# A change to a kernel

A Trainium2 kernel in raw Bass. Each change is traced through the code before it is run; then its result is given, and at the end why.

## The inputs

From the reference program:

~~~python
kernel_name = 'mk_decoder_preln_d2_seqx_r8_778fd9'
~~~

The reference program's inputs, by name, type and shape:

~~~text
x: float32 [128, 64, 128]
ctx_1024: float32 [128, 64, 128]
mask_Bx1xS2_bk0: bool [128, 1, 64]
L0_attn_wq: float32 [128, 128]
L0_attn_bq: float32 [128]
L0_attn_wk: float32 [64, 128]
L0_attn_bk: float32 [64]
L0_attn_wv: float32 [64, 128]
L0_attn_bv: float32 [64]
L0_attn_wo: float32 [128, 128]
L0_attn_bo: float32 [128]
L0_attn_ln_g: float32 [128]
L0_attn_ln_b: float32 [128]
L0_xattn_Wq: float32 [128, 128]
L0_xattn_bq: float32 [128]
L0_xattn_Wk: float32 [128, 128]
L0_xattn_bk: float32 [128]
L0_xattn_Wv: float32 [128, 128]
L0_xattn_bv: float32 [128]
L0_xattn_We: float32 [128, 256]
L0_xattn_be: float32 [128]
L0_ffn_gamma: float32 [128]
L0_ffn_beta: float32 [128]
L0_ffn_w_q: float32 [2048, 128]
L0_ffn_keys: float32 [8, 32, 2, 128]
L0_ffn_key_in: float32 [1024, 128]
L0_ffn_key_out: float32 [1024, 128]
L1_attn_q_w: float32 [128, 128]
L1_attn_q_b: float32 [128]
L1_attn_k_w: float32 [128, 128]
L1_attn_k_b: float32 [128]
L1_attn_v_w: float32 [128, 128]
L1_attn_v_b: float32 [128]
L1_attn_o_w: float32 [128, 128]
L1_attn_o_b: float32 [128]
L1_xattn_W_out: float32 [128, 128]
L1_xattn_scale: float32 []
L1_xattn_log_C: float32 []
L1_ffn_router_w: float32 [128, 8]
L1_ffn_up_w: float32 [8, 128, 512]
L1_ffn_down_w: float32 [8, 512, 128]
~~~

## The kernel

This version passes the check below. Parts that the changes do not touch are left out, as marked.

~~~python
from contextlib import ExitStack
import numpy as np
import concourse.bass as bass
from concourse import mybir
P = 128
SEQ = 64
HEADS = 16
DH = P // HEADS
PAIRS = HEADS // 2
SETS = 2
PER_SET = HEADS // SETS
PARTS = 3
# ... lines 13 to 50 left out
    def before(self, n, base=0):
# ... lines 52 to 58 left out
def need(eng, sem, value):
    if isinstance(value, int) and value <= 0:
        return
    eng.wait_ge(sem, value)
# ... lines 63 to 79 left out
def build(nc, x, ctxT, ctx, mask, consts, rows, cols, wq0, wk0, wv0, wo0, xWq, xWk, xWvT, xWeT, wqk, keysT, key_inT,
          key_out, wq1, wk1, wv1, wo1, wout, scal, router, up, down, out):
    NT = x.shape[0] // P
    NG = NT // GROUP
    with ExitStack() as es:
        def sb(name, shape, dt=F32):
            return es.enter_context(nc.sbuf_tensor(name, shape, dt))
        def sem(name):
            return es.enter_context(nc.semaphore(name))
# ... lines 89 to 106 left out
        rs = sb("rstd", [P, NT])
        t64 = sb("t64", [P, 8, NT])
        sc = sb("scalars", [P, 32])
# ... lines 110 to 238 left out
        psG = ps[:, 4:6, :].rearrange("p b (c d) -> p (b c) d", d=P)
        psH = ps[:, 6:8, :].rearrange("p b (c d) -> p (b c) d", d=P)
        psM = bank(6, 0)
        psSim = ps[:, 7, :]
        psU = [ps[:, 2 * n:2 * n + 2, :].rearrange("p b (c d) -> p (b c) d", d=DUO * P) for n in range(RING)]
        psD, psGB = [bank(4 + n, 0, DUO * P) for n in range(2)], bank(6, 0, DUO * P)
        GB = Mk[:, :].rearrange("p (u n) -> p u n", u=2)
        gates_of = t64[:, 0:8, :].rearrange("p n t -> p (n t)")[:, 0:2 * DUO * 2 * MOE].rearrange("p (u t n) -> p u t n", u=2, t=DUO)
        psGT = ps[0:2 * MOE, 7, DUO * P:2 * DUO * P]
        psB = bank(7, 0, DUO * P).rearrange("p (t d) -> p t d", t=DUO)
        cTv = cT[:, :].rearrange("p (t b q) -> p t b q", b=2, q=SEQ)
        cTt = cT[:, :].rearrange("p (t d) -> p t d", d=P)
        xTt = xT_all.rearrange("p (t d) -> p t d", d=P)
        cT_duo = cT[:, :].rearrange("p (t d) -> p t d", d=DUO * P)
        xs_duo = xs[:, :, :].rearrange("p (s t) d -> p s t d", t=DUO)
        xs_g, o_g, xT_g, cT_g = by_group(xs), by_group(o_all), by_group(xTt), by_group(cTt)
        rs_g, mean_g = group_cols(rs[:, :]), group_cols(mv[:, 0, :])
        loaded, ctx_loaded, tables, experts_in, stored = sem("loaded"), sem("ctxT_loaded"), sem("tables_loaded"), sem("experts_loaded"), sem("stored")
        X_PARTS = 4
        x_in = [sem(f"x_part{n}_in") for n in range(X_PARTS)]
        ctx_in = [sem("ctx_tile0_in"), sem("ctx_tile1_in")]
# ... lines 260 to 266 stand in the diff
        s_done, mx_ready, less_max, probs_ready = sem("scores_done"), sem("max_ready"), sem("less_max"), sem("probs_ready")
        turned, turned_ready = sem("probsT_done"), sem("probsT_ready")
        sT_done, tanh_done, pv_done = sem("scoresT_done"), sem("tanh_done"), sem("pv_done")
        rec_ready, o_ready, oT_done, oT_ready = sem("rec_ready"), sem("o_ready"), sem("oT_done"), sem("oT_ready")
        y_done, y_used = sem("y_done"), sem("y_used")
        x_added, x_seen = sem("x_added"), sem("x_seen")
        ln_step, ln_gain, ln_ready, squares_done = sem("ln_step"), sem("ln_gain"), sem("ln_ready"), sem("squares_done")
        o_seen, xT_seen, sim_seen, ln_seen, y_seen, pe_seen = sem("o_seen"), sem("xT_seen"), sem("sim_seen"), sem("ln_seen"), sem("y_seen"), sem("pe_seen")
        e_done, vT_done, e_ready, vT_ready, v_raw, v_ready = (
            sem("e_done"), sem("vT_done"), sem("e_ready"), sem("vT_ready"), sem("v_raw"), sem("v_ready"))
        xs_done, xmx_ready, nmx_ready, p_ready, pT_raw, pT_ready, xo_done, rden_ready, xrec_ready = (
            sem("xscores_done"), sem("xmax_ready"), sem("xnegmax_ready"), sem("xprobs_ready"), sem("xprobsT_raw"),
            sem("xprobsT_ready"), sem("xout_done"), sem("rden_ready"), sem("xrec_ready"))
        bn_done = sem("bn_done")
        xb_ready, sim_done, v8_ready, d_ready, ex_ready = (
            sem("xb_ready"), sem("sim_done"), sem("v8_ready"), sem("d_ready"), sem("ex_ready"))
        t8_ready, z_ready, rz_ready = sem("t8_ready"), sem("z_ready"), sem("rz_ready")
        ee_ready, ep_ready, ww_ready, g_part = sem("ee_ready"), sem("ep_ready"), sem("ww_ready"), sem("g_part")
        cd_ready, cd_seen = sem("cd_ready"), sem("cd_seen")
        h_done, h_ready, hg_ready, m_done = sem("h_done"), sem("h_ready"), sem("hg_ready"), sem("m_done")
        y_used_x, y_used_m = sem("xout_used"), sem("memory_used")
        lg_done, lg_ready, lg_less_max, le_ready = sem("lg_done"), sem("lg_ready"), sem("lg_less_max"), sem("le_ready")
        a_step, a_split, w_step, w_split = sem("a_step"), sem("a_split"), sem("w_step"), sem("w_split")
        d_step, d_split, pick_ready, g_turned, gT_ready, g_ready = sem("d_step"), sem("d_split"), sem("pick_ready"), sem("gates_turned_done"), sem("gates_turned_ready"), sem("gates_taken")
        up_done, hid_ready, h_up_ready, h_split, down_done = (
            sem("up_done"), sem("hidden_ready"), sem("hidden_up_ready"), sem("hidden_split"), sem("down_done"))
        gb_done, gb_ready = sem("gates_spread_done"), sem("gates_spread_ready")
        prod_ready, acc_done, back_done, out_ready = sem("prod_ready"), sem("acc_done"), sem("back_done"), sem("out_ready")
# ... lines 295 to 304 left out
        def _(sp):
            loads = [
# ... lines 307 to 311 left out
                (mask4[:, :], mask), (sc[:, 0:2], scal),
# ... lines 313 to 319 left out
            for dst, src in loads:
                sp.dma_start(dst, src).then_inc(loaded, 16)
# ... lines 322 to 335 left out
            ov = out.rearrange("(t p) d -> p t d", p=P)
            parts = 4
            for n in range(parts):
                a, b = n * NT // parts, (n + 1) * NT // parts
                sp.wait_ge(out_ready, b // DUO)
                sp.dma_start(ov[:, a:b, :], xs[:, a:b, :]).then_inc(stored, 16)
            sp.wait_ge(stored, 16 * parts)
        @block.gpsimd
        def _(pool):
            pool.memset(ones[:, :], 1.0).then_inc(ones_ready, 1)
            own_head = C("own_head").unsqueeze(1).unsqueeze(3).to_broadcast([P, SETS, PER_SET, SEQ])
            def spread(base):
                def seg(T):
                    u = T.u
                    if base == ATTN["cross1"]:
                        pool.wait_ge(aT_ready, T.now(NORM["cross1"]))
                        need(pool, sT_done, T.before(2))
                    else:
                        pool.wait_ge(kc_ready, T.now(base))
                        need(pool, s_done, T.step(SETS, -SETS, base))
                    pool.tensor_tensor(KX[:, u].rearrange("p g (h k) -> p g h k", h=PER_SET),
# ... lines 357 to 364 stand in the diff
                pool.wait_ge(ln_step, T.now())
                pool.sem_inc(ln_seen, 1)
                pool.tensor_tensor(o, o, R("g0").unsqueeze(1).to_broadcast([P, GROUP, P]), ALU.mult).then_inc(ln_gain, 1)
                pool.wait_ge(ln_gain, T.now())
# ... lines 369 to 379 stand in the diff
                best = EX[:, T.u, NS:].rearrange("p (n k) -> p n k", k=TOPK)
                need(pool, t8_ready, T.before(1))
                pool.tensor_tensor(CD.rearrange("p h (i j) -> p h i j", i=TOPK),
                                   best[:, 0:PH].unsqueeze(3).to_broadcast([P, PH, TOPK, TOPK]),
                                   best[:, PH:].unsqueeze(2).to_broadcast([P, PH, TOPK, TOPK]), ALU.mult).then_inc(cd_ready, 1)
            def outer(first, last):
                def seg(T):
                    pool.wait_ge(ex_ready, T.now())
                    for h in range(first, last):
                        a, b = NKEY * h, NKEY * (PH + h)
                        need(pool, ww_ready, T.step(PH, h + 1 - HRING))
                        pool.tensor_tensor(EE[:, h % HRING, :].rearrange("p (i j) -> p i j", i=NKEY),
                                           EX[:, T.u, a:a + NKEY].unsqueeze(2).to_broadcast([P, NKEY, NKEY]),
                                           EX[:, T.u, b:b + NKEY].unsqueeze(1).to_broadcast([P, NKEY, NKEY]),
# ... lines 394 to 403 stand in the diff
            pool.wait_ge(d_step, 1)
            pool.tensor_tensor(d_low[:, :, :, :], down_w, d_up[:, :, :, :].bitcast(F32), ALU.subtract).then_inc(d_split, 1)
        @block.scalar
        def _(act):
            act.wait_ge(loaded, 16 * N_LOADS)
            act.activation(sc[:, 2:3], sc[:, 1:2], ACT.Exp).then_inc(bound_ready, 1)
            act.wait_ge(folds_done, 1)
# ... lines 411 to 419 stand in the diff
                    need(act, projected, T.before(2, projected_base))
                    act.activation(aT[:, T.u, :], psA, ACT.Copy).then_inc(aT_ready, 1)
                return seg
            def exps(base):
                def seg(T):
                    act.wait_ge(less_max, T.step(SETS, SETS, base))
                    act.activation(PQ[:, T.u, :], PQ[:, T.u, :], ACT.Exp).then_inc(probs_ready, 1)
                return seg
            def copy_probsT(base, half):
                def seg(T):
                    act.wait_ge(turned, T.step(2, half + 1, base))
                    if half == 0:
                        need(act, pv_done, T.before(2, base))
                    act.activation(PT[:, T.u, half * 512:half * 512 + 512], psPT[:, half, :], ACT.Copy).then_inc(turned_ready, 1)
                return seg
            def copy_k(base):
                def seg(T):
                    act.wait_ge(k_done, T.now(base))
                    need(act, kx_ready, T.before(2, base))
                    for g in range(SETS):
                        ins = act.activation(KC[:, T.u, g, :], psKc[:, g, :], ACT.Identity, bias=bk_s[:, g:g + 1])
                    ins.then_inc(kc_ready, 1)
                return seg
            def copy_q(base):
                def seg(T):
                    act.wait_ge(q_done, T.now(base))
                    need(act, s_done, T.step(SETS, -SETS, base))
                    for g in range(SETS):
                        for b in range(2):
                            part = slice(SEQ * b, SEQ * b + SEQ)
                            ins = act.activation(QB[part, T.u, g, part], psQ[part, g, :], ACT.Identity, bias=bq_s[part, g:g + 1])
                    ins.then_inc(qb_ready, 1)
                return seg
            def copy_oT(base):
                def seg(T):
                    act.wait_ge(oT_done, T.now(base))
# ... lines 456 to 468 stand in the diff
                for t in range(GROUP):
# ... lines 470 to 482 stand in the diff
                need(act, e_done, T.before(2))
                act.activation(aTg[:, T.u], psAx, ACT.Copy).then_inc(aT_ready, 1)
            def entangle(T):
                u = T.u
                act.wait_ge(e_done, T.now())
                need(act, xs_done, T.before(2))
                act.activation(ent[:, u], psE, ACT.Tanh, bias=sc[:, 12:13]).then_inc(e_ready, 1)
                act.wait_ge(vT_done, T.now())
                need(act, v_raw, T.before(2))
                act.activation(VT[:, u], psVT, ACT.Identity, bias=K("xbv")).then_inc(vT_ready, 1)
            def x_exps(T):
                u = T.u
                act.wait_ge(v_raw, T.now())
                need(act, xo_done, T.before(2))
                act.activation(Vt[:, u], psVx, ACT.Copy).then_inc(v_ready, 1)
                act.wait_ge(nmx_ready, T.now())
                need(act, pT_raw, T.before(2))
                need(act, rden_ready, T.before(2))
                for b in range(2):
                    part = slice(SEQ * b, SEQ * b + SEQ)
                    ins = act.activation(PB[part, u, :, part], SX[part, u], ACT.Exp, scale=XSCALE)
                ins.then_inc(p_ready, 1)
            def copy_pT(T):
                act.wait_ge(pT_raw, T.now())
# ... lines 507 to 518 stand in the diff
                act.activation(xb[:, T.u, :], xTt[:, T.t, :], ACT.Identity, scale=sc[:, 13:14], bias=sc[:, 14:15])\
                    .then_inc(xb_ready, 1)
            def key_exps(T):
                act.wait_ge(d_ready, T.now())
                act.activation(EX[:, T.u, :], EX[:, T.u, :], ACT.Exp).then_inc(ex_ready, 1)
            def shares(first, last):
                def seg(T):
                    act.wait_ge(rz_ready, T.now())
                    for h in range(first, last):
                        act.wait_ge(ee_ready, T.step(PH, h + 1))
                        need(act, ww_ready, T.step(PH, h + 1 - 2))
                        act.activation(psEP[h % 2], EE[:, h % HRING, :], ACT.Copy, scale=RZ[:, T.u, h:h + 1]).then_inc(ep_ready, 1)
                return seg
            def hidden(T):
                act.wait_ge(h_done, T.now())
# ... lines 534 to 545 stand in the diff
                act.wait_ge(sT_done, T.now())
                need(act, pv_done, T.before(2, b2))
                act.activation(PT[:, T.u, :], psST, ACT.Tanh, scale=sc[:, 3:4]).then_inc(tanh_done, 1)
            def bounded_exps(T):
                act.wait_ge(tanh_done, T.now())
                act.activation(PT[:, T.u, :], PT[:, T.u, :], ACT.Exp, scale=sc[:, 2:3], bias=tile_col(mbias[:, :], T))\
                    .then_inc(probs_ready, 1)
            def copy_q_as_is(T):
                act.wait_ge(aT_raw, T.now(NORM["cross1"]))
# ... lines 555 to 561 stand in the diff
            def keep_aT(T):
                act.wait_ge(aT_raw, T.now(NORM["routing"]))
                need(act, lg_done, T.before(2))
                act.activation(cT_g[:, T.t], psAg[T.u], ACT.Copy)
                act.activation(aTg[:, T.u], psAg[T.u], ACT.Copy).then_inc(aT_ready, 1)
            staggered(nc, act, NG, [(1, keep_aT)])
            act.wait_ge(lg_less_max, 1)
            act.activation(le, le, ACT.Exp).then_inc(le_ready, 1)
            act.wait_ge(phase, PHASE["experts"])
            def gelu(T, e):
                n = e % RING
                act.wait_ge(up_done, T.step(MOE, e + 1))
                need(act, h_split, T.step(MOE, e + 1 - RING))
                act.activation(hid[n], psU[n], ACT.Gelu_apprx_tanh).then_inc(hid_ready, 1)
            def upper_half(T, e):
                n = e % RING
                act.wait_ge(hid_ready, T.step(MOE, e + 1))
                need(act, down_done, T.step(MOE, e + 1 - RING))
                act.activation(h_up[:, n], hid[n], ACT.Copy).then_inc(h_up_ready, 1)
            def keep_gates(T, e):
                act.wait_ge(gb_done, T.step(MOE, e + 1))
                need(act, prod_ready, T.step(MOE, e - 1))
# ... lines 584 to 594 left out
        def _(pe):
            pe.wait_ge(loaded, 16 * N_LOADS)
            pe.wait_ge(ones_ready, 1)
            pe.wait_ge(quantised, 1)
            pe.matmul(bank(3, 0, 4), ones[:, :], sc[:, 4:8], start=True, stop=True).then_inc(sums_done, 1)
# ... lines 600 to 721 left out
            def out_project(ready, rbase, base, src, w, shared=None):
                def seg(T):
                    pe.wait_ge(ready, T.now(rbase))
                    need(pe, y_used, T.before(1, base))
                    if shared is not None:
                        sem, n, sbase = shared
                        pe.wait_ge(sem, T.ahead(n, sbase, NT))
                    pe.matmul(psY, src(T.u), w, start=True, stop=True).then_inc(y_done, 1)
# ... lines 730 to 878 left out
            def down_project(T, e):
# ... lines 880 to 883 left out
                pe.matmul(psGB, pick[0:2 * MOE, e:e + 1].to_broadcast([2 * MOE, P]), gT[0:2 * MOE, T.u, :], start=True, stop=True)\
# ... lines 885 to 893 left out
                pe.wait_ge(acc_done, T.step(MOE, MOE))
                pe.wait_ge(gT_ready, T.ahead(2, 0, NT // DUO))
                need(pe, out_ready, T.before(1))
                for t in range(DUO):
                    ins = pe.transpose(psB[:, t, :], acc[:, T.u, t * P:t * P + P], ident)
                ins.then_inc(back_done, 1)
            def ups(e):
                return lambda T: up_project(T, e)
            def downs(e):
                return lambda T: down_project(T, e)
            def between(first, last):
                def seg(T):
                    for e in range(first, last):
                        up_project(T, e)
                        down_project(T, e - RING)
                return seg
            pe.wait_ge(pick_ready, 1)
            pe.wait_ge(w_split, 1)
            pe.wait_ge(d_split, 1)
            staggered(nc, pe, NT // DUO, [(1, ups(0)), (2, downs(MOE - 2)), (1, ups(1)), (2, downs(MOE - 1)), (0, turn_gates),
                                          (1, between(2, 6)), (2, back), (1, between(6, MOE))])
# ... lines 915 to 926 stand in the diff
                dve.tensor_reduce(t64[:, 3, first:last], xs[:, first:last, :], X, ALU.max)
                dve.tensor_reduce(t64[:, 4, first:last], xs[:, first:last, :], X, ALU.min)
                def input_stats(T):
                    dve.bn_stats(st_all[:, T.t + first, :], xs[:, T.t + first, :])
                staggered(nc, dve, last - first, [(0, input_stats)])
            dve.wait_ge(loaded, 16 * N_LOADS)
            quant = ((wq0_s, P * P), (wk0_s, 2 * SEQ * P), (small[:, WV0, :], 2 * SEQ * P),
                     (small[:, WO0, :], P * P))
            for n, (w, count) in enumerate(quant):
                dve.tensor_reduce(sc[:, 4 + n:5 + n], w, X, ALU.add, apply_absolute_value=True)
                dve.drain()
            dve.sem_inc(quantised, 1)
            dve.wait_ge(sums_done, 1)
            for n, (w, count) in enumerate(quant):
                dve.tensor_scalar(sc[:, 16 + n:17 + n], bank(3, n, 1), 1.0 / count, 1e-5, ALU.mult, ALU.max)
            dve.drain()
            dve.reciprocal(sc[:, 20:24], sc[:, 16:20])
            dve.tensor_scalar(sc[:, 24:25], sc[:, 16:17], HSCALE, None, ALU.mult)
            dve.drain()
            for n, (w, count) in enumerate(quant):
                dve.tensor_scalar(w, w, sc[:, 20 + n:21 + n], MAGIC, ALU.mult, ALU.add)
                dve.drain()
                dve.tensor_scalar(w, w, -MAGIC, 1.0, ALU.add, ALU.min)
                dve.drain()
                if n < 3:
                    dve.tensor_scalar(w, w, -1.0, sc[:, 24:25] if n == 0 else sc[:, 16 + n:17 + n], ALU.max, ALU.mult)
# ... lines 953 to 960 left out
            dve.tensor_tensor(sc[:, 12:13], bank(4, 0, 1), K("xbe"), ALU.add)
            dve.tensor_scalar(sc[:, 3:4], sc[:, 0:1], HSCALE, None, ALU.mult)
            dve.tensor_copy(mbias[:, :], mask4[:, :].bitcast(U8))
            dve.wait_ge(bound_ready, 1)
            dve.drain()
            dve.tensor_scalar(mbias[:, :], mbias[:, :], NEG, sc[:, 2:3], ALU.mult, ALU.subtract)
            dve.wait_ge(folds_ready, 1)
            def blank_values(name):
                for u in range(2):
                    dve.tensor_copy(VB[:, u, :], C(name))
                dve.memset(QB[:, :, :, :], 0.0)
            def bias_columns(bq, bk):
                dve.tensor_copy(bq_s[:, :], K(bq))
                dve.tensor_copy(bk_s[:, :], K(bk))
            dve.drain()
            dve.memset(sc[:, 25:26], -MAGIC)
            blank_values("vones_pairs")
            bias_columns("bq0", "bk0")
            def row_moments():
                dve.drain()
                even, odd = st_all[:, :, 1], st_all[:, :, 4]
                dve.tensor_tensor(mv[:, 0, :], even, odd, ALU.add)
                dve.tensor_tensor(t64[:, 0, :], even, odd, ALU.subtract)
                dve.tensor_tensor(mv[:, 1, :], st_all[:, :, 2], st_all[:, :, 5], ALU.add)
                dve.drain()
                dve.tensor_scalar(mv[:, 0, :], mv[:, 0, :], 0.5, None, ALU.mult)
                dve.scalar_tensor_tensor(out=t64[:, 0, :], in0=t64[:, 0, :], scalar=0.25, in1=t64[:, 0, :], op0=ALU.mult, op1=ALU.mult)
                dve.drain()
                dve.scalar_tensor_tensor(out=mv[:, 1, :], in0=mv[:, 1, :], scalar=1.0 / P, in1=t64[:, 0, :], op0=ALU.mult, op1=ALU.add)
# ... lines 990 to 996 stand in the diff
            dve.drain()
# ... lines 998 to 1004 stand in the diff
                dve.tensor_tensor(t64[:, 7, :], largest, factor, ALU.mult)
                dve.drain()
                dve.tensor_scalar(t64[:, 7, :], t64[:, 7, :], 1e-5, 1.0 / 127.0, ALU.max, ALU.mult)
                dve.drain()
                dve.reciprocal(t64[:, 4, :], t64[:, 7, :])
                if back is None:
                    dve.tensor_copy(s_in[:, 1, :], t64[:, 7, :])
                else:
                    dve.tensor_scalar(s_in[:, 1, :], t64[:, 7, :], back, None, ALU.mult)
                dve.drain()
                dve.tensor_tensor(s_in[:, 0, :], t64[:, 4, :], factor, ALU.mult)
                dve.drain()
            quant_factors(t64[:, 3, :], rs[:, :])
            dve.sem_inc(phase, 1)
            def quantised_rows(T):
                u = T.u
                need(dve, aT_raw, T.before(2, NORM["attn0"]))
                dve.tensor_scalar(xn[:, u, :], xs[:, T.t, :], tile_col(mv[:, 0, :], T), tile_col(s_in[:, 0, :], T), ALU.subtract, ALU.mult)\
                    .then_inc(xn_step, 1)
                dve.wait_ge(xn_step, T.step(2, 1))
                dve.tensor_scalar(xn[:, u, :], xn[:, u, :], MAGIC, -MAGIC, ALU.add, ALU.add).then_inc(xn_step, 1)
# ... lines 1026 to 1035 left out
            def normed_rows(base):
                def seg(T):
                    need(dve, aT_raw, T.before(2, base))
                    dve.tensor_scalar(xn[:, T.u, :], xs[:, T.t, :], tile_col(mv[:, 0, :], T), tile_col(rs[:, :], T), ALU.subtract, ALU.mult)\
# ... lines 1040 to 1060 left out
            def less_maxima(base, g):
                def seg(T):
# ... lines 1063 to 1065 left out
                    dve.tensor_tensor(set_of(PQ, T.u, g), psS[:, heads, :],
                                      mx[:, T.u, heads].unsqueeze(2).to_broadcast([P, PER_SET, SEQ]), ALU.subtract).then_inc(less_max, 1)
                return seg
            def normalised(base, obase):
                def seg(T):
                    u = T.u
                    dve.wait_ge(pv_done, T.now(base))
                    dve.reciprocal(rec[:, u, 0:HEADS], psOq[:, :, DH]).then_inc(rec_ready, 1)
# ... lines 1074 to 1077 left out
                    dve.tensor_tensor(to.rearrange("p (h d) -> p h d", h=HEADS), psOq[:, :, 0:DH],
                                      rec[:, u, 0:HEADS].unsqueeze(2).to_broadcast([P, HEADS, DH]), ALU.mult).then_inc(o_ready, 1)
                return seg
            st_g = by_group(st_all[:, :, :])
            def stats_of_new(T):
                dve.drain()
# ... lines 1084 to 1086 left out
                def seg(T):
                    u = T.u
                    dve.wait_ge(y_done, T.now(base))
                    if bias is None:
                        dve.tensor_tensor(xs[:, T.t, :], psY, xs[:, T.t, :], ALU.add).then_inc(y_used, 1)
                        stats_of_new(T)
                        return
                    if scale is None:
                        dve.tensor_tensor(ytmp[:, u, :], psY, bias, ALU.add).then_inc(y_used, 1)
                    else:
                        dve.scalar_tensor_tensor(out=ytmp[:, u, :], in0=psY, scalar=tile_col(scale[:, :], T), in1=bias, op0=ALU.mult,
                                                 op1=ALU.add).then_inc(y_used, 1)
                    dve.wait_ge(y_used, T.now(base))
                    dve.tensor_tensor(xs[:, T.t, :], xs[:, T.t, :], ytmp[:, u, :], ALU.add)
                    stats_of_new(T)
                return seg
            def output_stats(T):
                dve.wait_ge(o_ready, T.now())
                dve.sem_inc(o_seen, 1)
                dve.bn_stats(st_all[:, T.t, :], o_all[:, T.t, :])
            b0 = ATTN["attn0"]
            staggered(nc, dve, NT, [(5, normalised(b0, None)), (3, maxima(b0, 0)), (3, maxima(b0, 1)), (3, less_maxima(b0, 0)), (3, less_maxima(b0, 1)),
# ... lines 1109 to 1115 stand in the diff
                    o = o_g[:, T.t, t, :]
                    ins = dve.tensor_scalar(o, o, mean_g[:, T.t, t:t + 1], rs_g[:, T.t, t:t + 1], ALU.subtract, ALU.mult)
                ins.then_inc(ln_step, 1)
            def output_max(T):
                dve.wait_ge(ln_ready, T.now())
                dve.tensor_reduce(group_cols(t64[:, 3, :])[:, T.t], o_g[:, T.t], X, ALU.max, apply_absolute_value=True)
            staggered(nc, dve, NG, [(0, output_norm), (3, output_max)])
            dve.wait_ge(squares_done, NT)
# ... lines 1124 to 1130 stand in the diff
            def quantised_output(T):
                u = T.u
                need(dve, aT_raw, T.before(2, NORM["out0"]))
                for t in range(GROUP):
                    ins = dve.tensor_scalar(xng[:, u, t, :], o_g[:, T.t, t, :], quant_g[:, T.t, t:t + 1], MAGIC, ALU.mult, ALU.add)
                ins.then_inc(xn_ready, 1)
            def scaled_projection(T):
                dve.wait_ge(y_done, T.now(PROJ["out0"]))
                need(dve, x_added, T.before(2))
                for t in range(GROUP):
                    ins = dve.scalar_tensor_tensor(out=yg[:, T.u, t, :], in0=psYg[T.u][:, t, :], scalar=back_g[:, T.t, t:t + 1],
                                                   in1=R("bo0"), op0=ALU.mult, op1=ALU.add)
                ins.then_inc(y_used, 1)
            def stats_of_added(T):
                dve.wait_ge(x_added, T.now())
                dve.sem_inc(x_seen, 1)
                for t in range(GROUP):
# ... lines 1148 to 1154 stand in the diff
            def x_maxima(T):
                u = T.u
                dve.wait_ge(xs_done, T.now())
                dve.tensor_reduce(xden[:, 0, u, :], psSx, X, ALU.max).then_inc(xmx_ready, 1)
                dve.wait_ge(xmx_ready, T.now())
                need(dve, p_ready, T.before(2))
                dve.tensor_tensor(SX[:, u], psSx, xden[:, 0, u, :].unsqueeze(2).to_broadcast([P, GROUP, SEQ]), ALU.subtract)\
                    .then_inc(nmx_ready, 1)
            def x_sums(T):
                u = T.u
                dve.wait_ge(p_ready, T.now())
                dve.tensor_reduce(xden[:, 1, u, :], PB[:, u], X, ALU.add).then_inc(rden_ready, 1)
                dve.wait_ge(rden_ready, T.now())
                dve.reciprocal(xden[:, 2, u, :], xden[:, 1, u, :]).then_inc(xrec_ready, 1)
            def add_cross(T):
                u = T.u
                dve.wait_ge(xrec_ready, T.now())
                dve.wait_ge(xo_done, T.now())
                for t in range(GROUP):
                    ins = dve.scalar_tensor_tensor(out=xs_g[:, T.t, t, :], in0=psXO[:, t, :], scalar=xden[:, 2, u, t:t + 1],
                                                   in1=xs_g[:, T.t, t, :], op0=ALU.mult, op1=ALU.add)
                ins.then_inc(y_used_x, 1)
                dve.drain()
                for t in range(GROUP):
# ... lines 1179 to 1185 stand in the diff
                dve.sem_inc(xT_seen, 1)
                dve.bn_stats(bnst[:, T.t, :], xT_g[:, T.t].rearrange("p t d -> p (t d)")).then_inc(bn_done, 1)
            staggered(nc, dve, NG, [(0, normed_groups(NORM["bn"])), (2, feature_stats)])
# ... lines 1189 to 1195 stand in the diff
            dve.drain()
            dve.tensor_tensor(sc[:, 14:15], K("beta"), sc[:, 29:30], ALU.subtract)
            dve.wait_ge(aT_ready, NORM["bn"] + NG)
            dve.drain()
            dve.sem_inc(phase, 1)
            sim = psSim.rearrange("p (n k) -> p n k", k=NKEY)
            def top_keys(T):
                dve.wait_ge(sim_done, T.now())
                dve.sem_inc(sim_seen, 1)
                for n in range(2 * PH):
                    ins = dve.max(V8[:, T.u, n, :], sim[:, n, :])
                ins.then_inc(v8_ready, 1)
            def less_best(T):
                u = T.u
                dve.wait_ge(v8_ready, T.now())
                need(dve, ee_ready, T.step(PH, -PH))
                dve.tensor_tensor(EX[:, u, NS:].rearrange("p (n k) -> p n k", k=TOPK), V8[:, u],
                                  V8[:, u, :, 0:1].to_broadcast([P, 2 * PH, TOPK]), ALU.subtract)
                dve.tensor_tensor(EX[:, u, 0:NS].rearrange("p (n k) -> p n k", k=NKEY), sim,
                                  V8[:, u, :, 0:1].to_broadcast([P, 2 * PH, NKEY]), ALU.subtract).then_inc(d_ready, 1)
            def top_pairs(T):
                dve.wait_ge(cd_ready, T.now())
# ... lines 1218 to 1224 left out
            def pair_shares(T):
                dve.wait_ge(z_ready, T.now())
                dve.reciprocal(RZ[:, T.u, :], Z[:, T.u, :]).then_inc(rz_ready, 1)
            def chosen(first, last):
                def seg(T):
                    for h in range(first, last):
                        dve.wait_ge(ep_ready, T.step(PH, h + 1))
                        need(dve, g_part, T.step(PH, h + 1 - HRING))
                        dve.scalar_tensor_tensor(out=WW[:, h % HRING, :], in0=EE[:, h % HRING, :], scalar=T8[:, T.u, h, TOPK - 1:TOPK],
                                                 in1=psEP[h % 2], op0=ALU.is_ge, op1=ALU.mult).then_inc(ww_ready, 1)
                return seg
            def gated(T):
                dve.wait_ge(h_ready, T.now())
                dve.wait_ge(g_part, T.step(PH, PH))
                need(dve, m_done, T.before(1))
                dve.tensor_tensor(HG, psG, HT, ALU.mult).then_inc(hg_ready, 1)
            def add_memory(T):
                dve.wait_ge(m_done, T.now())
                dve.tensor_tensor(xs[:, T.t, :], psM, xs[:, T.t, :], ALU.add).then_inc(y_used_m, 1)
                stats_of_new(T)
            staggered(nc, dve, NT, [(1, chosen(0, 1)), (2, gated), (0, top_keys), (0, less_best), (1, chosen(1, 2)), (2, add_memory),
# ... lines 1246 to 1252 stand in the diff
            dve.sem_inc(phase, 1)
            b1 = ATTN["attn1"]
            staggered(nc, dve, NT, [(5, normalised(b1, OUTT["attn1"])), (6, add_output("attn1", R("bo1"))), (3, maxima(b1, 0)), (3, maxima(b1, 1)),
# ... lines 1256 to 1262 stand in the diff
            b2 = ATTN["cross1"]
            def ctx_values(T):
                u = T.u
                dve.wait_ge(ctx_in[u], T.pair * 16 + 16)
                need(dve, pv_done, T.before(2, b2))
                for b in range(2):
                    part = slice(SEQ * b, SEQ * b + SEQ)
                    ins = dve.tensor_copy(VBh[part, u, :, b, 0:DH], ctile[part, u, :].rearrange("p (h d) -> p h d", h=HEADS))
                ins.then_inc(vb_ready, 1)
            def place_heads(T):
                u = T.u
                dve.wait_ge(k_done, T.now(b2))
                need(dve, sT_done, T.before(2))
                for b in range(2):
                    part = slice(SEQ * b, SEQ * b + SEQ)
                    ins = dve.tensor_copy(QB[part, u, :, part], psKd[part])
                ins.then_inc(qb_ready, 1)
            def normalised_heads(T):
                u = T.u
                dve.wait_ge(pv_done, T.now(b2))
                r = rec[0:SEQ, u, :].rearrange("p (h b) -> p h b", h=HEADS)
                dve.reciprocal(r, psOh[:, :, :, DH]).then_inc(rec_ready, 1)
                dve.wait_ge(rec_ready, T.now(b2))
                need(dve, oT_done, T.before(2, OUTT["cross1"]))
                dve.tensor_tensor(O[0:SEQ, u].rearrange("p b (h d) -> p h b d", h=HEADS), psOh[:, :, :, 0:DH],
                                  r.unsqueeze(3).to_broadcast([SEQ, HEADS, 2, DH]), ALU.mult).then_inc(o_ready, 1)
# ... lines 1289 to 1295 stand in the diff
                dve.tensor_copy(by_group(lg)[:, T.t], psRg[T.u])
                for t in range(GROUP):
                    ins = dve.max(l8_of[:, T.u, t, :], psRg[T.u][:, t, :])
                ins.then_inc(lg_ready, 1)
            def keep_largest(T):
                dve.wait_ge(lg_ready, T.now())
                dve.tensor_copy(by_group(l8)[:, T.t], l8_of[:, T.u])
            staggered(nc, dve, NG, [(5, keep_largest), (4, logits), (0, normed_groups(NORM["routing"]))])
            dve.drain()
            dve.tensor_tensor(le, lg, l8[:, :, 0:1].to_broadcast([P, NT, MOE]), ALU.subtract).then_inc(lg_less_max, 1)
            dve.tensor_tensor(lw, lg, l8[:, :, MOE_K - 1:MOE_K].to_broadcast([P, NT, MOE]), ALU.is_ge)
            dve.wait_ge(le_ready, 1)
            dve.drain()
            dve.tensor_tensor(lw, lw, le, ALU.mult)
            dve.drain()
            dve.tensor_reduce(lz[:, 0, :], lw, X, ALU.add)
            dve.drain()
            dve.reciprocal(lz[:, 1, :], lz[:, 0, :])
            dve.drain()
            dve.tensor_tensor(lw, lw, lz[:, 1, :].unsqueeze(2).to_broadcast([P, NT, MOE]), ALU.mult)
            dve.drain()
            dve.tensor_copy(lw_up[:, :, :], lw)
            dve.tensor_copy(pick[:, :], C("pick"))
            dve.drain()
            dve.tensor_copy(gates_at[:, :, 0:MOE], lw_up[:, :, :].bitcast(F32))
            dve.tensor_tensor(gates_at[:, :, MOE:2 * MOE], lw, lw_up[:, :, :].bitcast(F32), ALU.subtract).then_inc(pick_ready, 1)
            dve.drain()
# ... lines 1323 to 1442 left out
~~~

## The check

Each version is built for the chip and then run in the instruction-level simulator with its race detector on. The run must end, and the outputs must be finite and agree with the reference within bounds. A version can fail by a data race, a semaphore race, a deadlock, NaN or inf, wrong values, a read of memory that it has not written, or a refusal by the build. The simulator fills memory that was never written with NaN and refuses most reads of bytes that still belong to an earlier tile. The race detector takes semaphore waits and drains, with what follows from them, as order. Queue order serves between TensorE's matmuls and transposes, except in the row-tile case below; on another engine it does not order a compute instruction's write after an earlier compute instruction's read, whatever the distance. It also counts as data races, when nothing orders them, two engines on one PSUM bank and 32-partition quadrant, reads included; two matmuls from different row tiles of one tiling mode into one bank and quadrant; and two Pool instructions in which different Q7 cores both read or both write the same 16 partitions, the cores being counted from each operand's start partition. A wait on an engine's compute instruction covers its earlier compute instructions. Most reads of SBUF or PSUM bytes last written under another tensor's name are refused, padding included.

## Change 1, to the kernel above

~~~diff
--- before.py
+++ after.py
@@ -260,7 +260,7 @@
         ones_ready, sums_done, quantised, folds_done, folds_ready, bound_ready = (
             sem("ones_ready"), sem("sums_done"), sem("quantised"), sem("folds_done"), sem("folds_ready"), sem("bound_ready"))
         phase = sem("phase_ready")
-        var_ready, std_ready = sem("var_ready"), sem("std_ready")
+        var_ready, root_ready = sem("var_ready"), sem("root_ready")
         xn_step, xn_ready, aT_raw, aT_ready = sem("xn_step"), sem("xn_ready"), sem("aT_raw"), sem("aT_ready")
         q_done, k_done, v_done = sem("q_done"), sem("k_done"), sem("v_done")
         qb_ready, kc_ready, kx_ready, vb_ready = sem("qb_ready"), sem("kc_ready"), sem("kx_ready"), sem("vb_ready")
@@ -357,8 +357,16 @@
                                        KC[:, u].unsqueeze(2).to_broadcast([P, SETS, PER_SET, SEQ]), own_head, ALU.mult)\
                         .then_inc(kx_ready, 1)
                 return seg
+            pool.memset(sc[:, 24:25], -0.5).then_inc(ones_ready, 1)
+            pool.wait_ge(ones_ready, 2)
+            def roots(n, dst, width=NT):
+                pool.wait_ge(var_ready, n)
+                pool.tensor_tensor(dst, t64[:, 0, 0:width], sc[:, 24:25].to_broadcast([P, width]), ALU.pow).then_inc(root_ready, 1)
+            roots(1, rs[:, :])
+            roots(2, t64[:, 6, :])
             pool.wait_ge(phase, PHASE["attn0"])
             staggered(nc, pool, NT, [(0, spread(ATTN["attn0"]))])
+            roots(3, rs[:, :])
             pool.wait_ge(phase, PHASE["norm0"])
             def gain_and_shift(T):
                 o = o_g[:, T.t]
@@ -369,11 +377,15 @@
                 pool.sem_inc(ln_seen, 1)
                 pool.tensor_tensor(o, o, R("b0").unsqueeze(1).to_broadcast([P, GROUP, P]), ALU.add).then_inc(ln_ready, 1)
             staggered(nc, pool, NG, [(0, gain_and_shift)])
+            roots(4, t64[:, 6, :])
             def add_projection(T):
                 pool.wait_ge(y_used, T.now(PROJ["out0"]))
                 pool.sem_inc(y_seen, 1)
                 pool.tensor_tensor(xs_g[:, T.t], xs_g[:, T.t], yg[:, T.u], ALU.add).then_inc(x_added, 1)
             staggered(nc, pool, NG, [(0, add_projection)])
+            roots(5, rs[:, :])
+            roots(6, rs[:, :])
+            roots(7, sc[:, 28:29], 1)
             pool.wait_ge(phase, PHASE["memory"])
             def best_pairs(T):
                 pool.wait_ge(ex_ready, T.now())
@@ -394,10 +406,13 @@
                                            ALU.mult).then_inc(ee_ready, 1)
                 return seg
             staggered(nc, pool, NT, [(1, outer(0, 6)), (0, best_pairs), (1, outer(6, PH))])
+            roots(8, rs[:, :])
             pool.wait_ge(phase, PHASE["attn1"])
             staggered(nc, pool, NT, [(0, spread(ATTN["attn1"]))])
+            roots(9, rs[:, :])
             pool.wait_ge(phase, PHASE["cross1"])
             staggered(nc, pool, NT, [(0, spread(ATTN["cross1"]))])
+            roots(10, rs[:, :])
             pool.wait_ge(w_step, 1)
             pool.tensor_tensor(w_low[:, :, :], up_w, w_up[:, :, :].bitcast(F32), ALU.subtract).then_inc(w_split, 1)
             pool.tensor_copy(d_up[:, :, :, :], down_w).then_inc(d_step, 1)
@@ -411,9 +426,6 @@
             act.activation(small[:, A1, :], bank(0, 0), ACT.Copy)
             act.activation(small[:, A2, :], bank(0, P), ACT.Copy)
             act.activation(Mk[:, :], ps[:, 1, :], ACT.Copy).then_inc(folds_ready, 1)
-            def deviations(n, width=NT):
-                act.wait_ge(var_ready, n)
-                act.activation(t64[:, 1, 0:width], t64[:, 0, 0:width], ACT.Sqrt).then_inc(std_ready, 1)
             def copy_aT(base, projected, projected_base):
                 def seg(T):
                     act.wait_ge(aT_raw, T.now(base))
@@ -456,13 +468,10 @@
                     need(act, y_done, T.before(2, PROJ["attn1" if base == OUTT["attn1"] else "cross1"]))
                     act.activation(OT[:, T.u, :], psOT, ACT.Copy).then_inc(oT_ready, 1)
                 return seg
-            deviations(1)
-            deviations(2)
             act.wait_ge(phase, PHASE["attn0"])
             b0 = ATTN["attn0"]
             staggered(nc, act, NT, [(1, copy_aT(NORM["attn0"], v_done, b0)), (4, copy_probsT(b0, 0)), (1, copy_k(b0)),
                                     (4, copy_probsT(b0, 1)), (1, copy_q(b0)), (3, exps(b0))])
-            deviations(3)
             def squares(T):
                 act.wait_ge(ln_ready, T.now())
                 need(act, squares_done, T.step(GROUP, -GROUP))
@@ -470,13 +479,11 @@
                     act.activation(aTg[:, T.u, t, :], o_g[:, T.t, t, :], ACT.Square, accum_out=group_cols(t64[:, 2, :])[:, T.t, t:t + 1])\
                         .then_inc(squares_done, 1)
             staggered(nc, act, NG, [(0, squares)])
-            deviations(4)
             def copy_ints(T):
                 act.wait_ge(aT_raw, T.now(NORM["out0"]))
                 need(act, y_done, T.before(2, PROJ["out0"]))
                 act.activation(ints[:, T.u], psAg[T.u], ACT.Identity, bias=sc[:, 25:26]).then_inc(aT_ready, 1)
             staggered(nc, act, NG, [(1, copy_ints)])
-            deviations(5)
             act.wait_ge(phase, PHASE["cross0"])
             def copy_xnT(T):
                 act.wait_ge(aT_raw, T.now(NORM["cross0"]))
@@ -507,12 +514,10 @@
                 need(act, xo_done, T.before(2))
                 act.activation(PBT[:, T.u], psXT, ACT.Copy).then_inc(pT_ready, 1)
             staggered(nc, act, NG, [(1, copy_xnT), (3, copy_pT), (2, x_exps), (1, entangle)])
-            deviations(6)
             def keep_xT(T):
                 act.wait_ge(aT_raw, T.now(NORM["bn"]))
                 act.activation(xT_g[:, T.t], psAg[T.u], ACT.Copy).then_inc(aT_ready, 1)
             staggered(nc, act, NG, [(1, keep_xT)])
-            deviations(7, 1)
             act.wait_ge(phase, PHASE["memory"])
             def normed(T):
                 need(act, sim_done, T.before(2))
@@ -534,12 +539,10 @@
                 need(act, hg_ready, T.before(1))
                 act.activation(HT, psH, ACT.Gelu).then_inc(h_ready, 1)
             staggered(nc, act, NT, [(2, shares(0, 3)), (1, key_exps), (2, shares(3, 7)), (2, hidden), (0, normed), (2, shares(7, PH))])
-            deviations(8)
             act.wait_ge(phase, PHASE["attn1"])
             b1 = ATTN["attn1"]
             staggered(nc, act, NT, [(1, copy_aT(NORM["attn1"], v_done, b1)), (4, copy_probsT(b1, 0)), (5, copy_oT(OUTT["attn1"])),
                                     (1, copy_k(b1)), (4, copy_probsT(b1, 1)), (1, copy_q(b1)), (3, exps(b1))])
-            deviations(9)
             act.wait_ge(phase, PHASE["cross1"])
             b2 = ATTN["cross1"]
             def tanhs(T):
@@ -555,7 +558,6 @@
                 need(act, kx_ready, T.before(2, b2))
                 act.activation(KC[:, T.u], psKc, ACT.Copy).then_inc(aT_ready, 1)
             staggered(nc, act, NT, [(3, tanhs), (5, copy_oT(OUTT["cross1"])), (1, copy_q_as_is), (3, bounded_exps)])
-            deviations(10)
             act.wait_ge(phase, PHASE["routing"])
             act.wait_ge(experts_in, 32)
             act.activation(w_up[:, :, :], up_w, ACT.Copy).then_inc(w_step, 1)
@@ -915,12 +917,10 @@
         @block.vector
         def _(dve):
             seen = [0]
-            def rsqrt(dst, src, width=NT):
+            def rsqrt(src, width=NT):
                 seen[0] += 1
                 dve.tensor_scalar(t64[:, 0, 0:width], src, EPS, None, ALU.add).then_inc(var_ready, 1)
-                dve.wait_ge(std_ready, seen[0])
-                dve.reciprocal(dst, t64[:, 1, 0:width])
-                dve.drain()
+                dve.wait_ge(root_ready, seen[0])
             for n in range(X_PARTS):
                 first, last = n * NT // X_PARTS, (n + 1) * NT // X_PARTS
                 dve.wait_ge(x_in[n], 16)
@@ -990,7 +990,7 @@
                 dve.drain()
             row_moments()
             mean, var = mv[:, 0, :], mv[:, 1, :]
-            rsqrt(rs[:, :], var)
+            rsqrt(var)
             dve.tensor_tensor(t64[:, 5, :], rs[:, :], rs[:, :], ALU.mult)
             dve.tensor_tensor(t64[:, 3, :], t64[:, 3, :], mean, ALU.subtract)
             dve.tensor_tensor(t64[:, 4, :], mean, t64[:, 4, :], ALU.subtract)
@@ -998,7 +998,7 @@
             dve.tensor_tensor(t64[:, 5, :], t64[:, 5, :], var, ALU.mult)
             dve.tensor_tensor(t64[:, 3, :], t64[:, 3, :], t64[:, 4, :], ALU.max)
             dve.drain()
-            rsqrt(t64[:, 6, :], t64[:, 5, :])
+            rsqrt(t64[:, 5, :])
             dve.tensor_tensor(rs[:, :], rs[:, :], t64[:, 6, :], ALU.mult)
             dve.drain()
             def quant_factors(largest, factor, back=None):
@@ -1109,7 +1109,7 @@
                                     (5, output_stats), (3, place_v(b0, R("bv0"))),
                                     (0, quantised_rows)])
             row_moments()
-            rsqrt(rs[:, :], var)
+            rsqrt(var)
             dve.sem_inc(phase, 1)
             def output_norm(T):
                 for t in range(GROUP):
@@ -1124,7 +1124,7 @@
             dve.drain()
             dve.tensor_scalar(t64[:, 5, :], t64[:, 2, :], 1.0 / P, None, ALU.mult)
             dve.drain()
-            rsqrt(t64[:, 6, :], t64[:, 5, :])
+            rsqrt(t64[:, 5, :])
             quant_factors(t64[:, 3, :], t64[:, 6, :], sc[:, 19:20])
             dve.sem_inc(phase, 1)
             quant_g, back_g = group_cols(s_in[:, 0, :]), group_cols(s_in[:, 1, :])
@@ -1148,7 +1148,7 @@
                     dve.bn_stats(st_g[:, T.t, t, :], xs_g[:, T.t, t, :])
             staggered(nc, dve, NG, [(0, quantised_output), (3, scaled_projection), (5, stats_of_added)])
             row_moments()
-            rsqrt(rs[:, :], var)
+            rsqrt(var)
             dve.memset(PB[:, :, :], 0.0)
             dve.drain()
             dve.sem_inc(phase, 1)
@@ -1179,7 +1179,7 @@
                     dve.bn_stats(st_g[:, T.t, t, :], xs_g[:, T.t, t, :])
             staggered(nc, dve, NG, [(2, x_maxima), (3, x_sums), (4, add_cross), (0, normed_groups(NORM["cross0"]))])
             row_moments()
-            rsqrt(rs[:, :], var)
+            rsqrt(var)
             dve.sem_inc(phase, 1)
             def feature_stats(T):
                 dve.wait_ge(aT_ready, T.now(NORM["bn"]))
@@ -1189,7 +1189,7 @@
             dve.wait_ge(bn_done, NG)
             dve.bn_aggr(sc[:, 26:28], bnst[:, :, :].rearrange("p t s -> p (t s)"))
             dve.drain()
-            rsqrt(sc[:, 28:29], sc[:, 27:28], 1)
+            rsqrt(sc[:, 27:28], 1)
             dve.tensor_tensor(sc[:, 13:14], sc[:, 28:29], K("gamma"), ALU.mult)
             dve.drain()
             dve.tensor_tensor(sc[:, 29:30], sc[:, 26:27], sc[:, 13:14], ALU.mult)
@@ -1246,7 +1246,7 @@
                                     (1, chosen(2, 6)), (0, top_pairs), (0, pair_sums), (1, chosen(6, 7)), (0, pair_shares),
                                     (1, chosen(7, PH))])
             row_moments()
-            rsqrt(rs[:, :], var)
+            rsqrt(var)
             blank_values("vones_pairs")
             bias_columns("bq1", "bk1")
             dve.drain()
@@ -1256,7 +1256,7 @@
                                     (3, less_maxima(b1, 0)), (3, less_maxima(b1, 1)),
                                     (3, place_v(b1, R("bv1"))), (0, normed_rows(NORM["attn1"]))])
             row_moments()
-            rsqrt(rs[:, :], var)
+            rsqrt(var)
             blank_values("vones_heads")
             dve.drain()
             dve.sem_inc(phase, 1)
@@ -1289,7 +1289,7 @@
             staggered(nc, dve, NT, [(6, add_output("cross1", None)), (3, ctx_values), (0, normed_rows(NORM["cross1"])),
                                     (2, place_heads), (4, normalised_heads)])
             row_moments()
-            rsqrt(rs[:, :], var)
+            rsqrt(var)
             dve.sem_inc(phase, 1)
             def logits(T):
                 dve.wait_ge(lg_done, T.now())
~~~

### Trace

**Step 1. Hunks in order.**
- Semaphores: `std_ready` becomes `root_ready`.
- Pool start: `pool.memset(sc[:, 24:25], -0.5)` with a second `ones_ready` increment, `pool.wait_ge(ones_ready, 2)`, and the helper `roots`. `roots` reads `t64[:, 0]` and `sc[:, 24:25]` and writes `dst` with `ALU.pow`. `roots(1, rs)` and `roots(2, t64[:, 6])` follow.
- Pool, later: `roots(3)` to `roots(10)` between phases, with `rs`, `t64[:, 6]`, or `sc[:, 28:29]` at width 1.
- Scalar: `deviations` and its ten calls go, with the Sqrt into `t64[:, 1]`.
- Vector: `rsqrt` loses `dst`, the reciprocal and the drain. It waits on `root_ready`. Ten call sites change their arguments.

**Step 2. Counts of `roots` against `rsqrt`.** The Vector calls in order are: input `var`, `t64[:, 5]` for `t64[:, 6]`, `var` after attn0, `t64[:, 5]` after `squares_done`, `var` after out0, `var` after cross0, `sc[:, 27:28]`, `var` after memory, `var` after attn1, `var` after cross1. That is ten. The Pool destinations are `rs`, `t64 6`, `rs`, `t64 6`, `rs`, `rs`, `sc 28` at width 1, `rs`, `rs`, `rs`. Each pair agrees in place and width. Call n increments `var_ready` to n and Pool waits for n, and `seen[0]` is n at the `root_ready` wait. The handshake is one to one.

**Step 3. Can Pool's queue position block?** For n=3, Pool has finished `spread(ATTN["attn0"])`, which needs `kc_ready` and `s_done` only, and Vector reaches its call after the attn0 loop. For n=5, `add_projection` is done before `stats_of_added` can finish. For n=6 and 7 Pool has no work between them. For n=8 Pool has finished `outer`, whose products feed `chosen`. For n=10 Pool sits before `w_step`, and Vector raises the routing phase after that root. At n=1 Pool waits on Vector, which at that point needs, in the printed lines, `x_in`, `loaded`, `sums_done`, `folds_ready`, `bound_ready`. Of those only `sums_done` depends on Pool, through `ones_ready` at 1, incremented earlier. No cycle appears.

**Step 4. Buffers of the handshake.** `t64[:, 0]` is written by `dve.tensor_scalar(t64[:, 0, 0:width], src, EPS, ...)`, which increments `var_ready`; Pool's wait covers it. The next Vector write of `t64[:, 0]` comes after `dve.wait_ge(root_ready, seen[0])`. Pool's writes of `rs` come after `var_ready`, and that wait covers Vector's earlier reads of `rs`. Readers of `rs`, such as `dve.tensor_tensor(t64[:, 5, :], rs[:, :], rs[:, :], ALU.mult)`, follow the `root_ready` wait, so the dropped drain is not missed. All operands lie in SBUF, so the Trainium skill's PSUM page, which bars GpSimd from PSUM, is respected. It does not say whether Pool supports `pow`.

**Step 5. The removed Scalar block.** Its `std_ready` increment went with it, and no printed line still waits on `std_ready`. `t64[:, 1]` then has no printed reader. Vector did also learn through it that earlier Scalar work had finished. `blank_values` rewrites `QB`, which Scalar's `copy_q` wrote, but `s_done` follows `qb_ready` and `y_done` follows that, so Vector's `y_done` wait still gives the order, subject to PE lines left out.

**Step 6. The exponent column.** Who else writes `sc[:, 24:25]`? The unchanged Vector code has:
`dve.tensor_scalar(sc[:, 24:25], sc[:, 16:17], HSCALE, None, ALU.mult)`
and later reads it in `sc[:, 24:25] if n == 0`. So column 24 is not free. It holds the scale of the first quantised weight, `wq0_s`. Neighbours in use are 20:24 (reciprocals), 25 (`-MAGIC`) and 26:30 (batch norm).

**Step 7. Are those two writes ordered?** Pool's queue: `pool.memset(ones...)` takes `ones_ready` to 1, then the memset of column 24 takes it to 2. Vector's write comes after `dve.wait_ge(sums_done, 1)`. `sums_done` is raised by the PE matmul, after `pe.wait_ge(ones_ready, 1)`. A value of 1 is met by the first memset alone. A wait on a compute instruction covers that engine's earlier compute instructions, not its later ones, so the second memset is not in that chain. `loaded` and `quantised` come from SP and Vector and say nothing about Pool. The other printed Vector waits before the write are on `x_in`. In the other direction, Pool waits on nothing of Vector's before the memset. The overview page of the Trainium skill says the engines are independent and synchronise only through semaphores. The two writes of the same 4 bytes on 128 partitions therefore have no order. Vector's read in the n=0 clamp has the same lack of order against the memset.

**Step 8. Does the `ones_ready` wait at 1 become ambiguous?** Both increments come from Pool's own queue, and the Pool wait at 2 needs both. There is no ambiguity between these two memset increments, so the finding stays one of data.

**Step 9. What value does Pool read?** `roots(1)` waits on `var_ready` 1, which Vector raises after its column 24 write. In practice the memset runs near the start and Vector's write much later, after loads and reductions. Column 24 then holds a clamped mean absolute weight times `HSCALE`, a positive number. No printed line puts -0.5 back. `pow` with that exponent gives a finite number that is not the inverse root, so `rs` and every normalisation would be wrong. If the memset landed late instead, the `wq0_s` scale would be wrong.

**Step 10. Weighing.** The column 24 write conflict is met in the preamble, on every schedule, before any root is taken. Wrong values would follow from the same column, later, at output comparison. A detector that credited the PE wait with both increments would leave only the wrong values. The handshake, the counts and the buffers otherwise close. The forecast is a data race between Pool's memset of `sc[:, 24:25]` and Vector's write of it, with wrong values as the second possibility.

Verdict before the run: it fails with a data race (chance of passing: 3 in 100).

### Result

The version failed with a data race.

~~~text
RaceCondition: Single-core race (core 0)
WRITE(scalars) without proper synchronization with prior op WRITE(scalars) which is Pool instruction #6, but this WRITE is only synchronized with Pool instructions through #5.
Prior Instruction I-133 :  PL Memset out=[dt.float32@scalars_set+24:[[32, 128], [1, 1]]] mode=Const constant=3204448256  update:S[ones_ready]++1
Current Instruction I-7055 : DVE TensorScalarPtr out=[dt.float32@scalars_set+24:[[32, 128], [1, 1]]] in=[dt.float32@scalars_set+16:[[32, 128], [1, 1]], 0.3535533905932738] op0=AluOpType.mult reverse0=False op1=AluOpType.bypass reverse1=False apply_transpose=False is_tensor_scalar_addr=False is_scalar_tensor_tensor=False is_tensor_tensor_scan=False negate_second_output=False 
~~~

## Trying a fix

Steps 6 and 7 found this: I-133 is the Pool memset of `scalars` column 24, its constant 3204448256 being -0.5, and I-7055 is Vector's write of `HSCALE` times column 16. A column of its own, likely 31, removes both the race and the lost exponent.

~~~diff
--- before.py
+++ after.py
@@ -358,9 +358,9 @@
                         .then_inc(kx_ready, 1)
                 return seg
-            pool.memset(sc[:, 24:25], -0.5).then_inc(ones_ready, 1)
+            pool.memset(sc[:, 31:32], -0.5).then_inc(ones_ready, 1)
             pool.wait_ge(ones_ready, 2)
             def roots(n, dst, width=NT):
                 pool.wait_ge(var_ready, n)
-                pool.tensor_tensor(dst, t64[:, 0, 0:width], sc[:, 24:25].to_broadcast([P, width]), ALU.pow).then_inc(root_ready, 1)
+                pool.tensor_tensor(dst, t64[:, 0, 0:width], sc[:, 31:32].to_broadcast([P, width]), ALU.pow).then_inc(root_ready, 1)
             roots(1, rs[:, :])
             roots(2, t64[:, 6, :])
~~~

No printed line touches column 31, and `sc` has 32 columns, so no space is added. Column 24 returns to Vector alone, while Pool's wait for `ones_ready` at 2 still covers its exponent. The counts of all ten roots stay equal. What remains is a use of column 31 in a left-out line, an order that the removed Scalar waits gave, or the values of `pow`. These weigh less than the closed fault. Chance of passing: 85 in 100.

The patched version passed the check.

The run confirms that the race on column 24 is gone and that the outputs agree within bounds with the ten roots on Pool; the patched version was not run on a chip. The patch cures the fault: Pool and Vector no longer share the bytes, no order is added, and nothing of the change is given up. That column 31 is free was a guess at left-out lines, which the run bears out. A separate one-column tensor would serve as well, if space allows.

## Why change 1 failed

The deciding rule is the check's: a wait on an engine's compute instruction covers that engine's earlier compute instructions, not its later ones. A wait met by the first `ones_ready` increment therefore orders nothing against the second memset. Before the change Vector was the only printed user of column 24, with `dve.drain()` between its write and its read, so no semaphore was needed there.

A chip could be harmed too (not run): the overview page of the Trainium skill says engines synchronise only through semaphores. Whichever write lands last, either `roots` takes Vector's scale as exponent, or `wq0_s` is multiplied by -0.5, unless the memset lands after Vector's read in the n=0 clamp, since both need column 24.

The trace in hindsight. The forecast was right. Step 6 found that column 24 is already written, and step 7 decided it: `sums_done` carries only the first `ones_ready` increment. Both hold. Step 3's "only `sums_done` depends on Pool" is too narrow if PE raises `folds_done` (that line is left out): `folds_ready` then also stands behind `pe.wait_ge(ones_ready, 1)`, which the first memset meets, so there is still no cycle. Step 9's wrong values were not seen; the race stopped the check first, and the patched version, with column 31, does not have them. Step 5 rested partly on left-out PE lines, and step 4 left open whether Pool accepts `pow`. The patched version settles both for this check, since it keeps the handshake, the removal of the Scalar block and `ALU.pow` on Pool; for a chip it settles nothing.

To carry over. When a change parks a new constant in a column of a shared scratch tile, search every engine's code for other uses of that column. Where another engine uses it, check that the chain of waits between the two uses reaches the count of the new write, not only an earlier one. Order alone is not enough: neither value may be overwritten before its last read.
